# A change to a kernel

A Trainium2 kernel in raw Bass. Each change is traced through the code before it is run; then its result is given, and at the end why.

## The inputs

From the reference program:

~~~python
kernel_name = 'mk_prb_d1_jaxref_r4_e87aea'
_drawn_inputs = setup_inputs
def setup_inputs(seed: int=0):
    np.random.seed(seed)
    _w = jnp.asarray
    def _L0_attn_setup():
        import jax, jax.numpy as jnp
        import numpy as np
        B, S, D = (2, 512, 256)
        H = 16
        DK = 256
        DV = 256
        EPS = 1e-05
        key = jax.random.key(seed)
        k1, k2, k3, k4 = jax.random.split(key, 4)
        x = jax.random.normal(k1, (B, S, D), dtype=jnp.float32)
        Wq = jax.random.normal(k2, (DK, D), dtype=jnp.float32) * 0.02
        Wk = jax.random.normal(k3, (DK, D), dtype=jnp.float32) * 0.02
        Wv = jax.random.normal(k4, (DV, D), dtype=jnp.float32) * 0.02
        return {'x': x, 'Wq': Wq, 'Wk': Wk, 'Wv': Wv}
    _L0_attn_in = _L0_attn_setup()
    def _L0_ffn_setup():
        import jax, jax.numpy as jnp
        import numpy as np
        D_MODEL = 256
        HIDDEN = 1024
        NUM_EXPERTS = 8
        TOP_K = 2
        key = jax.random.key(seed)
        k_x, k_g, k_in, k_out = jax.random.split(key, 4)
        bound_in = 1.0 / HIDDEN
        bound_out = 1.0 / D_MODEL
        x = jax.random.normal(k_x, (2, 512, D_MODEL), dtype=jnp.float32)
        w_gate = jax.random.uniform(k_g, (NUM_EXPERTS, D_MODEL), dtype=jnp.float32, minval=-D_MODEL ** (-0.5), maxval=D_MODEL ** (-0.5))
        w_in = jax.random.uniform(k_in, (NUM_EXPERTS, HIDDEN, D_MODEL), dtype=jnp.float32, minval=-bound_in, maxval=bound_in)
        w_out = jax.random.uniform(k_out, (NUM_EXPERTS, D_MODEL, HIDDEN), dtype=jnp.float32, minval=-bound_out, maxval=bound_out)
        return {'x': x, 'w_gate': w_gate, 'w_in': w_in, 'w_out': w_out}
    _L0_ffn_in = _L0_ffn_setup()
    _d = {'L0_attn_x': _L0_attn_in['x'], 'L0_attn_Wq': _L0_attn_in['Wq'], 'L0_attn_Wk': _L0_attn_in['Wk'], 'L0_attn_Wv': _L0_attn_in['Wv'], 'L0_ffn_w_gate': _L0_ffn_in['w_gate'], 'L0_ffn_w_in': _L0_ffn_in['w_in'], 'L0_ffn_w_out': _L0_ffn_in['w_out']}
    _x0 = _d['L0_attn_x']
    _d['L0_attn_x'] = jax.random.normal(jax.random.fold_in(jax.random.key(seed), 1), (4, 1024, 256), dtype=_x0.dtype)
    del _x0
    return _d
def setup_inputs(seed=0):
    import zlib
    import numpy as np
    out = dict(_drawn_inputs(seed))
    spreads = {}
    factors = {'L0_attn_Wq': 8.0,
     'L0_attn_Wk': 8.0,
     'L0_attn_Wv': 8.0,
     'L0_ffn_w_gate': 22.411,
     'L0_ffn_w_in': 8.0,
     'L0_ffn_w_out': 8.0}
    for name, (base, spread) in spreads.items():
        noise = np.random.default_rng([zlib.crc32(name.encode()), seed]).standard_normal(out[name].shape)
        drawn = base * np.exp(spread * noise) if base else spread * noise
        out[name] = jnp.asarray(drawn.astype(out[name].dtype))
    for name, factor in factors.items():
        out[name] = (out[name] * factor).astype(out[name].dtype)
    return out
~~~

## The kernel

This version passes the check below. Parts that the changes do not touch are left out, as marked.

~~~python
import concourse.bass as bass
from concourse import mybir
from contextlib import ExitStack
FP32 = mybir.dt.float32
FP32R = mybir.dt.float32r
BF16 = mybir.dt.bfloat16
ALU = mybir.AluOpType
ACT = mybir.ActivationFunctionType
AX = mybir.AxisListType
P = 128
EPS = 1e-5
BIG = 3e38
def attention_and_experts(nc, x, wq_t, wk_t, wv_t, wg_t, w_in, w_out_t, out):
    BATCH, S, D = x.shape
    T = BATCH * S
    NT = T // P
    KT = D // P
    HEADS = 16
    DH = D // HEADS
    NB = HEADS * BATCH
    TB = T // NB
    G = D // DH
    POS = TB * G
    NKT = POS // P
    HALF = POS // 2
    TC = 4
    CH = TC * P
    NC = T // CH
    BC = CH // TB
# ... lines 30 to 39 stand in the diff
    EARLY = BATCH - 1
    Y1 = NT - NKT
# ... lines 42 to 52 stand in the diff
            return ctx.enter_context(nc.sbuf_tensor(name, shape, dt))
        def sem(name, n=None):
            if n is None:
                return ctx.enter_context(nc.semaphore(name))
            return [ctx.enter_context(nc.semaphore(f"{name}{i}")) for i in range(n)]
        acc = sb("acc", [P, NT, D])
        xn = sb("xn", [P, NT, D])
# ... lines 60 to 66 left out
        onesm = sb("onesm", [P, P])
        xnc = sb("xnc", [P, 2, TC, D])
        xth = sb("xth", [P, 2, KT, CH], FP32R)
# ... lines 70 to 73 left out
        part = sb("part", [P, 4, TC])
# ... lines 75 to 80 left out
        zero = sb("zero", [P, 8])
        spare = sb("spare", [P, 2, TC, D])
# ... lines 83 to 93 left out
        first = sb("first", [P, NT])
# ... lines 95 to 102 left out
        wp = sb("wp", [P, 4, POS])
        win = [wp[:, 2 * s, :].rearrange("p (h d) -> p h d", h=HU) for s in range(2)]
# ... lines 105 to 122 stand in the diff
        ystat = sb("ystat", [P, NT, 6])
        bmv = sb("bmv", [P, BATCH, 2])
        dev2 = sb("dev2", [P, BATCH])
        bmean = sb("bmean", [P, BATCH, 2])
# ... lines 127 to 129 left out
        ps = ctx.enter_context(nc.psum_tensor("ps", [P, 8, 512], FP32))
        XT_BANK = (0, 1)
        QK_BANK = (2, 3, 2, 3)
# ... lines 133 to 142 stand in the diff
        stats_done = sem("stats_done")
        part_done = sem("part_done")
# ... lines 145 to 154 left out
        xt_stored = sem("xt_stored", 2)
# ... lines 156 to 158 left out
        v_ready = sem("v_ready", 2)
# ... lines 160 to 164 left out
        gap_done = sem("gap_done")
        gexp_done = sem("gexp_done")
# ... lines 167 to 176 stand in the diff
        mh_done = sem("mh_done")
        ml_done = sem("ml_done")
        xtt_in = sem("xtt_in", XS)
        y_ready = sem("y_ready", E // 2)
        ff_added = sem("ff_added", E // 2)
        ff_sum = sem("ff_sum")
        att_const = sem("att_const")
# ... lines 184 to 199 stand in the diff
        ystat_done = sem("ystat_done")
        fin_d = sem("fin_d")
        fin_pe = sem("fin_pe")
        fin_pool = sem("fin_pool")
        zd_done = sem("zd_done")
# ... lines 205 to 217 stand in the diff
                       v_d[bass.ds(n * TB, TB), o, :])
        block = ctx.enter_context(nc.Block())
        @block.sync
        def _(sp):
# ... lines 222 to 224 left out
            def load_weights(e, s):
# ... lines 226 to 229 left out
                rows = bass.ds(e * HID + s * HU * P, HU * P)
# ... lines 231 to 257 left out
            for h in range(2):
                load_weights(E - 1, h)
            for p in range(2):
                sp.wait_ge(xt_stored[p], 32 * NC // 2)
# ... lines 262 to 310 stand in the diff
                sp.wait_ge(o_done, i + 1)
                sp.dma_start(out_v[:, TC * c + t:TC * c + t + n, :], outs[p][:, t:t + n]).then_inc(o_out[p], 16)
            for p in range(4):
                sp.wait_ge(o_out[p], 16 * sum(slot == p for _, slot, _, _ in pieces))
        @block.gpsimd
        def _(pool):
# ... lines 317 to 325 left out
            with pool.Fori(0, NC // 2) as k:
                for p in range(2):
                    c = 2 * k + p
                    pool.wait_ge(mv_done, 2 * (c + 1))
                    nc.gpsimd.tensor_tensor(veps[:], var[:], epst[:, 0:TC], ALU.add).then_inc(veps_done, 1)
                    pool.wait_ge(veps_done, c + 1)
                    nc.gpsimd.tensor_tensor(rstd[:], veps[:], mhalf[:, 0:TC], ALU.pow).then_inc(rstd_done, 1)
                    pool.wait_ge(xn_done, TC * (c + 1))
# ... lines 334 to 360 stand in the diff
                                        xn[:, bass.ds(pair, 1), :].rearrange("p o d -> p (o d)"),
# ... lines 362 to 379 stand in the diff
                                        mhalf[:, 0:entries.stop - entries.start], ALU.pow).then_inc(fin_pool, 1)
            batch_rstd(0, slice(0, EARLY))
            residual(NB // 2 - 1)
            batch_rstd(1, slice(EARLY, BATCH))
        @block.scalar
        def _(act):
# ... lines 386 to 444 left out
                    chunk(2 * k + p, (k + p, 1 - p))
            chunk(NC - 2, (NC // 2 - 1, 1))
# ... lines 447 to 453 stand in the diff
                                  [:, :, bass.ds(c * CH + b * TB, TB)]).then_inc(dq_in[p], 16)
# ... lines 455 to 470 stand in the diff
            for p in range(2):
                act.wait_ge(xn_saved[p], NC // 2)
            act.wait_ge(ml_done, KT * E)
# ... lines 474 to 478 left out
                split_qk(2 * k + 1, 1, k)
# ... lines 480 to 510 stand in the diff
                first_tile = EARLY * TPB + TC * p
                for h in range(2):
                    t = slice(h * TC // 2, (h + 1) * TC // 2)
                    nc.scalar.activation(xnc[:, p, t], xn[:, first_tile + t.start:first_tile + t.stop, :], ACT.Identity,
                                         bias=bshift[:, EARLY:BATCH], scale=brstd[:, EARLY:BATCH]).then_inc(z_done, 1)
# ... lines 516 to 522 stand in the diff
                for t in range(TC):
                    nc.vector.bn_stats(st[:, t, :], acc[:, bass.ds(TC * c + t, 1), :].rearrange("p o d -> p (o d)")
# ... lines 525 to 605 left out
            def add_experts(t, banks):
                tile = acc[:, bass.ds(t, 1), :].rearrange("p o d -> p (o d)")
                for j in banks:
                    dve.wait_ge(y_ready[j], t + 1)
                    for h, total in enumerate((tile, odd[:])):
# ... lines 611 to 617 left out
                        else:
                            nc.vector.scalar_tensor_tensor(out=total, in0=product, scalar=gate, in1=total,
                                                           op0=ALU.mult, op1=ALU.add).then_inc(ff_added[j], 1)
                if banks[-1] == E // 2 - 1:
                    dve.wait_ge(ff_added[-1], 2 * t + 2)
# ... lines 623 to 683 stand in the diff
                    last_aggr = nc.vector.bn_aggr(bmv[:, b, :], ystat[:, b * TPB:(b + 1) * TPB, :].rearrange("p t s -> p (t s)"))
                last_aggr.then_inc(fin_d, 1)
            def deviations(part, entries):
                n = entries.stop - entries.start
                dve.wait_ge(fin_pe, 2 * part + 1)
                nc.vector.tensor_copy(bmean[:, entries], ps[:, 2 * part, 0:2 * n].rearrange("p (b s) -> p b s", s=2)
                                      ).then_inc(fin_d, 1)
                dve.wait_ge(fin_d, 7 * part + 2)
                nc.vector.tensor_tensor(dev2[:, entries], bmv[:, entries, 0], bmean[:, entries, 0],
                                        ALU.subtract).then_inc(fin_d, 1)
                dve.wait_ge(fin_d, 7 * part + 3)
                nc.vector.tensor_tensor(dev2[:, entries], dev2[:, entries], dev2[:, entries], ALU.mult).then_inc(fin_d, 1)
            def variances(part, entries):
                dve.wait_ge(fin_pe, 2 * part + 2)
                nc.vector.tensor_tensor(bvar[:, entries], bmean[:, entries, 1],
                                        ps[:, 2 * part + 1, 0:entries.stop - entries.start], ALU.add).then_inc(fin_d, 1)
                dve.wait_ge(fin_d, 7 * part + 5)
                nc.vector.tensor_scalar(bvar[:, entries], bvar[:, entries], EPS, None, ALU.add).then_inc(fin_d, 1)
                dve.wait_ge(fin_pool, part + 1)
                nc.vector.scalar_tensor_tensor(out=bshift[:, entries], in0=bmean[:, entries, 0], scalar=-1.0,
# ... lines 704 to 712 stand in the diff
            dve.wait_ge(ff_sum, NT)
            dve.wait_ge(fin_d, 7)
            for c in range(EARLY * NC // BATCH):
# ... lines 716 to 718 left out
                nc.vector.tensor_scalar(xnc[:, p], xn[:, TC * c:TC * (c + 1), :], brstd[:, b:b + 1], bshift[:, b:b + 1],
                                        ALU.mult, ALU.add).then_inc(zd_done, 1)
                dve.wait_ge(zd_done, c + 1)
# ... lines 722 to 728 stand in the diff
            deviations(1, late)
            variances(1, late)
# ... lines 731 to 740 left out
        def _(pe):
            def transposes(c, k, p):
                pe.wait_ge(xn_done, TC * (c + 1))
                pe.wait_ge(xtl_done, KT * c)
                for kt in range(KT):
                    for t in range(TC):
                        last = nc.tensor.transpose(ps[:, XT_BANK[kt], t * P:(t + 1) * P],
                                                   xnc[:, p, t, kt * P:(kt + 1) * P], ident[:])
                    last.then_inc(xt_psum[p], 1)
            def project_qk(c, p):
                pe.wait_ge(xtl_done, KT * (c + 1))
                for o in range(4):
                    pe.wait_ge(qk_evac, 4 * c + o - 1 if o > 1 else 4 * c)
                    products = [(w, v, kt) for w, v in ((wqkh, xth), (wqkh, xtl), (wqkl, xth)) for kt in range(KT)]
                    for i, (w, v, kt) in enumerate(products):
                        last = nc.tensor.matmul(ps[:, QK_BANK[o], :], w[:, o // 2, kt, (o % 2) * P:(o % 2 + 1) * P],
                                                v[:, p, kt, :], start=i == 0, stop=i == len(products) - 1)
                    last.then_inc(qk_ready, 1)
            def project_v(c, p, t):
# ... lines 760 to 763 left out
                for i, (x_t, w, kt) in enumerate(products):
                    last = nc.tensor.matmul(ps[:, bank, 0:D + E], x_t[:, p, kt, t * P:(t + 1) * P], w[:, kt, :],
                                            start=i == 0, stop=i == len(products) - 1)
                last.then_inc(v_ready[t % 2], 1)
            def expert_product(e, s):
# ... lines 769 to 771 left out
                for dh in range(KT):
                    for h in range(HU):
                        last = nc.tensor.matmul(ps[:, M_BANK[dh], 0:D], win[s][:, h, dh * P:(dh + 1) * P],
# ... lines 775 to 801 left out
            def y_bank(t, slot, j):
                pe.wait_ge(ff_added[j], 2 * t)
                products = [(v, m, kt) for kt in range(KT) for v, m in ((xtth, mth), (xtth, mtl), (xttl, mth))]
                for i, (v, m, kt) in enumerate(products):
                    last = nc.tensor.matmul(ps[:, Y_BANK[j], :], v[:, slot, kt, :],
# ... lines 807 to 810 left out
            for h in range(2):
                pe.wait_ge(v_evac[h], 2 * NC)
                pe.wait_ge(lg_evac[h], 2 * NC)
            with pe.Fori(0, Y1 // XS) as k:
                for slot in range(XS):
# ... lines 816 to 855 stand in the diff
                    pe.wait_ge(fin_d, 7 * part + 1)
                    nc.tensor.matmul(ps[:, 2 * part, 0:2 * n], onesm[:], bmv[:, entries, :].rearrange("p b s -> p (b s)"),
                                     start=True, stop=True).then_inc(fin_pe, 1)
                else:
# ... lines 860 to 888 stand in the diff
                for qt in range(NKT):
                    t = Y1 + NKT // 2 * n + qt // 2
                    if qt % 2 == 0:
# ... lines 892 to 910 stand in the diff
def build(nc, arrays, out_shape):
    args = [nc.dram_tensor(name, a.shape, mybir.dt.from_np(a.dtype), kind="ExternalInput").ap()
# ... lines 913 to 935 left out
~~~

## The check

Each version is built for the chip and then run in the instruction-level simulator with its race detector on. The run must end, and the outputs must be finite and agree with the reference within bounds. A version can fail by a data race, a semaphore race, a deadlock, NaN or inf, wrong values, a read of memory that it has not written, or a refusal by the build. The simulator fills memory that was never written with NaN and refuses most reads of bytes that still belong to an earlier tile. The race detector takes semaphore waits and drains, with what follows from them, as order. Queue order serves between TensorE's matmuls and transposes, except in the row-tile case below; on another engine it does not order a compute instruction's write after an earlier compute instruction's read, whatever the distance. It also counts as data races, when nothing orders them, two engines on one PSUM bank and 32-partition quadrant, reads included; two matmuls from different row tiles of one tiling mode into one bank and quadrant; and two Pool instructions in which different Q7 cores both read or both write the same 16 partitions, the cores being counted from each operand's start partition. A wait on an engine's compute instruction covers its earlier compute instructions. Most reads of SBUF or PSUM bytes last written under another tensor's name are refused, padding included.

## Change 1, to the kernel above

~~~diff
--- before.py
+++ after.py
@@ -30,10 +30,10 @@
     E, HID, _ = w_in.shape
     HU = HID // 2 // P
     VW = DH + 1
-    TERMS_Q = (0, 1, 2, 0, 1, 0)
-    TERMS_K = (0, 0, 0, 1, 1, 2)
-    FR = DH * len(TERMS_Q)
-    SR = FR + 3
+    TERMS = 3
+    FR = DH * TERMS
+    SR = FR + 2
+    ROWS = P // 2
     SLOTS = 4
     TPB = NT // BATCH
     XS = 4
@@ -42,11 +42,11 @@
     x_v = x.rearrange("a (t p) d -> p (a t) d", p=P)
     out_v = out.rearrange("a (t p) d -> p (a t) d", p=P)
     qk_d = nc.dram_tensor("qk_d", [2, KT * P, T], FP32, kind="Internal").ap()
-    third_d = nc.dram_tensor("third_d", [2, 3, NB * DH, POS], BF16, kind="Internal").ap()
+    feat_d = nc.dram_tensor("feat_d", [2, 2, NB * DH, POS], FP32, kind="Internal").ap()
     xth_d = nc.dram_tensor("xth_d", [KT, P, T], FP32, kind="Internal").ap()
     xtl_d = nc.dram_tensor("xtl_d", [KT, P, T], FP32, kind="Internal").ap()
     v_d = nc.dram_tensor("v_d", [T, 2, NKT * VW], FP32, kind="Internal").ap()
-    max_d = nc.dram_tensor("max_d", [2, P, 32], BF16, kind="Internal").ap()
+    max_d = nc.dram_tensor("max_d", [2, P, 32], FP32, kind="Internal").ap()
     ctx = ExitStack()
     with ctx:
         def sb(name, shape, dt=FP32):
@@ -105,18 +105,16 @@
         wout = [wp[:, 2 * s + 1, :].rearrange("p (h d) -> p h d", h=HU) for s in range(2)]
         dqk = [stage[:].rearrange("p k t -> p (k t)"), xnc[:].rearrange("p f t d -> p (f t d)")]
         dq = [[a[:, f * POS:(f + 1) * POS] for f in range(2)] for a in dqk]
-        room = [wp[:, i, :] for i in range(4)] + [spare[:, i].rearrange("p t d -> p (t d)") for i in range(2)]
-        room = [r.bitcast(BF16)[:, h * POS:(h + 1) * POS] for r in room for h in range(2)]
-        third = [[room[6 * p + 3 * f:6 * p + 3 * f + 3] for f in range(2)] for p in range(2)]
+        hi = [[wp[:, 2 * p + f, :].bitcast(FP32R) for f in range(2)] for p in range(2)]
         outs = [spare[:, i] for i in range(2)]
         outs += [stage[:, 2 * i:2 * i + 2].rearrange("p k (t d) -> p (k t) d", d=D) for i in range(2)]
-        qf = sb("qf", [SR, SLOTS, POS], BF16)
-        kf = sb("kf", [SR, SLOTS, POS], BF16)
+        qf = sb("qf", [P, SLOTS, POS], FP32R)
+        kf = xth[:].rearrange("p a k t -> p (a k) t")
         vb = sb("vb", [P, 2, NKT, VW])
         negm = sb("negm", [P, 2, NKT])
-        mrest = sb("mrest", [P, 2, NKT])
-        mpart = sb("mpart", [P, 2, 32], BF16)
-        mt32 = sb("mt32", [P, 2, 32], BF16)
+        mhi = sb("mhi", [P, 2, NKT], FP32R)
+        mpart = sb("mpart", [P, 2, 32])
+        mt32 = sb("mt32", [P, 2, 32])
         ot = sb("ot", [P, 4, 2, TB])
         rden = sb("rden", [P, 4, 4])
         att = sb("att", [P, D])
@@ -133,10 +131,9 @@
         V_BANK = (5, 6)
         M_BANK = (4, 7)
         MAX_BANK = (0, 2)
-        ST_BANK = (4, 5)
+        ST_BANK = (4, 5, 7)
         Y_BANK = (4, 5, 6, 7)
         PV_BANK = 6
-        TR_BANK = 7
         w_small = sem("w_small")
         x_in = sem("x_in", 2)
         const_step = sem("const_step")
@@ -167,10 +164,8 @@
         gates_done = sem("gates_done")
         dq_in = sem("dq_in", 2)
         hi_done = sem("hi_done", 2)
-        r1_done = sem("r1_done", 2)
-        mid_done = sem("mid_done", 2)
         lo_done = sem("lo_done", 2)
-        third_out = sem("third_out", 4)
+        feat_out = sem("feat_out", 4)
         w_in_s = sem("w_in_s", 2)
         first_half = sem("first_half")
         m_ready = sem("m_ready")
@@ -184,16 +179,15 @@
         feat_in = sem("feat_in", SLOTS)
         vb_in = sem("vb_in", 2)
         st_ready = sem("st_ready", 2)
-        exp_done = sem("exp_done", 2)
-        pv_done = sem("pv_done", 4)
+        exp_done = sem("exp_done")
+        pv_done = sem("pv_done")
         pv_evac = sem("pv_evac")
-        max_ready = sem("max_ready", 2)
-        max_done = sem("max_done", 2)
+        turn_ready = sem("turn_ready")
+        turn_done = sem("turn_done")
         msplit = sem("msplit")
         mt_done = sem("mt_done")
         mrow_out = sem("mrow_out", 2)
         mrow_in = sem("mrow_in", SLOTS)
-        tr_done = sem("tr_done")
         rden_done = sem("rden_done")
         norm_done = sem("norm_done")
         y_done = sem("y_done")
@@ -205,13 +199,29 @@
         z_done = sem("z_done")
         o_done = sem("o_done")
         o_out = sem("o_out", 4)
+        max_turn, row_turn = {}, {}
+        def next_turn():
+            return len(max_turn) + len(row_turn)
+        for n in range(2):
+            for qt in range(NKT):
+                max_turn[n, qt] = next_turn()
+        for n in range(NB):
+            for qt in range(NKT):
+                if n + 2 < NB:
+                    max_turn[n + 2, qt] = next_turn()
+                if qt == 4 and n % 2 == 0 and n > 0:
+                    row_turn[n // 2 - 1] = next_turn()
+        row_turn[NB // 2 - 1] = next_turn()
         def feature_loads(n):
             block_rows = bass.ds(n * DH, DH)
-            for first_row, terms in ((0, 3), (3, 2), (5, 1)):
-                rows = slice(first_row * DH, (first_row + terms) * DH)
-                yield qf, rows, third_d[0, 0:terms, block_rows, :]
-                yield kf, rows, third_d[1, first_row // 2 if terms < 3 else 0, block_rows, :
-                                        ].unsqueeze(0).to_broadcast([terms, DH, POS])
+            for half in range(2):
+                first = half * ROWS
+                keys = slice(half * HALF, (half + 1) * HALF)
+                yield (qf, slice(first, first + 2 * DH), slice(0, POS),
+                       feat_d[0, 0, block_rows, :].unsqueeze(0).to_broadcast([2, DH, POS]))
+                yield qf, slice(first + 2 * DH, first + FR), slice(0, POS), feat_d[0, 1, block_rows, :]
+                yield kf, slice(first, first + 2 * DH), slice(0, HALF), feat_d[1, 0:2, block_rows, keys]
+                yield kf, slice(first + 2 * DH, first + FR), slice(0, HALF), feat_d[1, 0, block_rows, keys]
         def value_loads(n, par):
             for o in range(2):
                 yield (vb[o * TB:(o + 1) * TB, par].rearrange("p k v -> p (k v)"),
@@ -262,49 +272,48 @@
             with sp.Fori(1, Y1 // XS) as k:
                 for slot in range(XS):
                     next_xt(XS * k + slot, slot)
-            def features(n, slot):
-                for dst, rows, source in feature_loads(n):
-                    sp.dma_start(dst[rows, slot, :], source).then_inc(feat_in[slot], 16)
-            def values(n, par):
+            def features(n):
+                slot = n % SLOTS
+                for dst, rows, columns, source in feature_loads(n):
+                    sp.dma_start(dst[rows, slot, columns].bitcast(FP32), source).then_inc(feat_in[slot], 16)
+            def values(n):
+                par = n % 2
                 for dst, source in value_loads(n, par):
                     sp.dma_start(dst, source).then_inc(vb_in[par], 16)
-            def max_rows(slot, par, nth, gen_in, gen_slot):
-                sp.wait_ge(mt_done, nth + 1)
-                sp.wait_ge(mrow_in[(slot + 2) % SLOTS], 16 * gen_in)
+            def max_rows(n):
+                slot, par = n % SLOTS, n % 2
+                sp.wait_ge(mt_done, n + 1)
+                if n >= 2:
+                    before = n - 2
+                    sp.wait_ge(mrow_in[before % SLOTS], 32 * (before // SLOTS + 1))
                 sp.dma_start(max_d[par], mt32[:, par]).then_inc(mrow_out[par], 16)
-                sp.wait_ge(mrow_out[par], 16 * (gen_slot + 1))
-                for c in range(3):
-                    sp.dma_start(qf[FR + c:FR + c + 1, slot, :].rearrange("o (t q r) -> o t q r", q=4, r=32),
-                                 max_d[par].rearrange("(q c t) r -> c t q r", q=4, c=4)[c:c + 1]
+                sp.wait_ge(mrow_out[par], 16 * (n // 2 + 1))
+                for half in range(2):
+                    first = half * ROWS + FR
+                    sp.dma_start(qf[first:first + 2, slot, :].bitcast(FP32).rearrange("c (t q r) -> c t q r", q=4, r=32),
+                                 max_d[par].rearrange("(q c t) r -> c t q r", q=4, c=4)[0:2]
                                  ).then_inc(mrow_in[slot], 16)
+            sp.wait_ge(att_const, 2)
             for f in range(2):
-                sp.wait_ge(third_out[f], 48)
+                sp.wait_ge(feat_out[f], 32)
             for t in range(Y1, NT):
                 if t - Y1 < SLOTS:
-                    features(t - Y1, t - Y1)
+                    features(t - Y1)
                 next_xt(t, t % XS)
             sp.wait_ge(v_stored, 16 * NC)
-            values(0, 0)
-            max_rows(0, 0, 0, 0, 0)
-            for s in third_out:
-                sp.wait_ge(s, 48 * NC // 2)
-            def step(i, u):
-                n = SLOTS * i + u
-                sp.wait_ge(pv_done[3], 2 * n)
-                values(n + 1, (u + 1) % 2)
-                m = u + 1
-                max_rows(m % SLOTS, m % 2, n + 1, 3 * (i if u == 0 else i + (m - 2) // SLOTS + 1),
-                         2 * i + m // 2)
-            def step_features(i, u):
-                for h in range(2):
-                    sp.wait_ge(st_ready[h], NKT * (SLOTS * i + u + 1))
-                features(SLOTS * i + u + SLOTS, u)
-            with sp.Fori(0, NB // SLOTS - 1) as i:
-                for u in range(SLOTS):
-                    step(i, u)
-                    step_features(i, u)
-            for u in range(SLOTS - 1):
-                step(NB // SLOTS - 1, u)
+            values(0)
+            max_rows(0)
+            for s in feat_out:
+                sp.wait_ge(s, 32 * NC // 2)
+            for n in range(NB - 1):
+                if n:
+                    sp.wait_ge(pv_done, NKT * n)
+                values(n + 1)
+                max_rows(n + 1)
+                if n + SLOTS < NB:
+                    for half in range(2):
+                        sp.wait_ge(st_ready[half], NKT * (n + 1))
+                    features(n + SLOTS)
             pieces = [(c, c % 4, 0, TC) for c in range(EARLY * NC // BATCH)]
             pieces += [(c, c % 4, h * TC // 2, TC // 2) for c in range(EARLY * NC // BATCH, NC) for h in range(2)]
             for i, (c, p, t, n) in enumerate(pieces):
@@ -334,27 +343,25 @@
                     nc.gpsimd.tensor_tensor(xn[:, bass.ds(TC * c, TC), :], xnc[:, p],
                                             zero[:, 0:TC].unsqueeze(2).to_broadcast([P, TC, D]),
                                             ALU.add).then_inc(xn_saved[p], 1)
+            for p in range(2):
+                pool.wait_ge(v_ready[p], 2 * NC)
+                pool.wait_ge(xt_stored[p], 32 * NC // 2)
+            nc.gpsimd.memset(kf.bitcast(FP32), 1.0).then_inc(att_const, 1)
             with pool.Fori(0, NC // 2) as k:
                 for p in range(2):
                     for f in range(2):
                         pool.wait_ge(hi_done[f], 2 * k + p + 1)
-                        nc.gpsimd.tensor_tensor(dq[p][f], dq[p][f], third[p][f][0], ALU.subtract).then_inc(r1_done[f], 1)
-                    for f in range(2):
-                        pool.wait_ge(mid_done[f], 2 * k + p + 1)
-                        nc.gpsimd.tensor_tensor(third[p][f][2], dq[p][f], third[p][f][1],
-                                                ALU.subtract).then_inc(lo_done[f], 1)
-            def max_thirds(nth, par, gen):
-                for s in range(2):
-                    pool.wait_ge(max_done[s], 4 * (nth + 1))
-                pool.wait_ge(mt_done, nth - 1 if not isinstance(nth, int) else max(nth - 1, 0))
-                c0, c1, c2 = (mpart[:, par, 8 * c:8 * c + 8] for c in range(3))
-                nc.gpsimd.tensor_tensor(c0, negm[:, par], zero[:], ALU.add).then_inc(msplit, 1)
-                pool.wait_ge(msplit, 4 * nth + 1)
-                nc.gpsimd.tensor_tensor(mrest[:, par], negm[:, par], c0, ALU.subtract).then_inc(msplit, 1)
-                pool.wait_ge(msplit, 4 * nth + 2)
-                nc.gpsimd.tensor_tensor(c1, mrest[:, par], zero[:], ALU.add).then_inc(msplit, 1)
-                pool.wait_ge(msplit, 4 * nth + 3)
-                nc.gpsimd.tensor_tensor(c2, mrest[:, par], c1, ALU.subtract).then_inc(msplit, 1)
+                        nc.gpsimd.tensor_tensor(dq[p][f], dq[p][f], hi[p][f].bitcast(FP32), ALU.subtract).then_inc(lo_done[f], 1)
+            def max_halves(n):
+                par = n % 2
+                pool.wait_ge(turn_done, max_turn[n, NKT - 1] + 1)
+                if n >= 2:
+                    pool.wait_ge(mt_done, n - 1)
+                nc.gpsimd.tensor_tensor(mhi[:, par], negm[:, par], zero[:], ALU.add).then_inc(msplit, 1)
+                pool.wait_ge(msplit, 3 * n + 1)
+                nc.gpsimd.tensor_tensor(mpart[:, par, 0:NKT], mhi[:, par].bitcast(FP32), zero[:], ALU.add).then_inc(msplit, 1)
+                nc.gpsimd.tensor_tensor(mpart[:, par, NKT:2 * NKT], negm[:, par], mhi[:, par].bitcast(FP32),
+                                        ALU.subtract).then_inc(msplit, 1)
             def residual(pair):
                 pool.wait_ge(norm_done, pair + 1)
                 nc.gpsimd.tensor_tensor(xn[:, bass.ds(pair, 1), :].rearrange("p o d -> p (o d)"),
@@ -362,18 +369,13 @@
                                         att[:], ALU.add).then_inc(y_done, 1)
             for p in range(2):
                 pool.wait_ge(xn_saved[p], NC // 2)
-            max_thirds(0, 0, 0)
-            max_thirds(1, 1, 0)
-            def pair_of_steps(j, residuals=True, maxima=True):
-                if residuals:
-                    residual(j - 1)
-                if maxima:
-                    max_thirds(2 * j + 2, 0, j + 1)
-                    max_thirds(2 * j + 3, 1, j + 1)
-            pair_of_steps(0, residuals=False)
-            with pool.Fori(1, NB // 2 - 1) as j:
-                pair_of_steps(j)
-            pair_of_steps(NB // 2 - 1, maxima=False)
+            max_halves(0)
+            max_halves(1)
+            for n in range(2, NB):
+                if n % 2 == 0 and n >= 4:
+                    residual(n // 2 - 2)
+                max_halves(n)
+            residual(NB // 2 - 2)
             def batch_rstd(part, entries):
                 pool.wait_ge(fin_d, 7 * part + 6)
                 nc.gpsimd.tensor_tensor(brstd[:, entries], bvar[:, entries],
@@ -447,7 +449,7 @@
             chunk(NC - 1)
             def load_qk(c, p, gen):
                 for f in range(2):
-                    act.wait_ge(third_out[2 * p + f], 48 * gen)
+                    act.wait_ge(feat_out[2 * p + f], 32 * gen)
                 for b in range(BC):
                     act.dma_start(dqk[p][b * DH:(b + 1) * DH].rearrange("d (g t) -> d g t", t=TB),
                                   qk_d.rearrange("f (g d) t -> d (f g) t", d=DH)
@@ -455,16 +457,11 @@
             def split_qk(c, p, gen):
                 act.wait_ge(dq_in[p], 16 * BC * (gen + 1))
                 for f in range(2):
-                    nc.scalar.copy(third[p][f][0], dq[p][f]).then_inc(hi_done[f], 1)
+                    nc.scalar.copy(hi[p][f], dq[p][f]).then_inc(hi_done[f], 1)
                 for f in range(2):
-                    act.wait_ge(r1_done[f], c + 1)
-                    nc.scalar.copy(third[p][f][1], dq[p][f]).then_inc(mid_done[f], 1)
-                for f in range(2):
-                    act.wait_ge(mid_done[f], c + 1)
                     act.wait_ge(lo_done[f], c + 1)
-                    for r in range(3):
-                        act.dma_start(third_d[f, r, bass.ds(c * P, P), :], third[p][f][r]
-                                      ).then_inc(third_out[2 * p + f], 16)
+                    for r, half in enumerate((hi[p][f].bitcast(FP32), dq[p][f])):
+                        act.dma_start(feat_d[f, r, bass.ds(c * P, P), :], half).then_inc(feat_out[2 * p + f], 16)
             act.wait_ge(gap_done, 1)
             nc.scalar.activation(ex[:], gap[:], ACT.Exp).then_inc(gexp_done, 1)
             act.wait_ge(stage_out, 16 * NC)
@@ -480,31 +477,30 @@
             load_qk(NC - 1, 1, NC // 2 - 1)
             split_qk(NC - 2, 0, NC // 2 - 1)
             split_qk(NC - 1, 1, NC // 2 - 1)
-            for s in third_out:
-                act.wait_ge(s, 48 * NC // 2)
-            def exps(n, kt):
-                for h in range(2):
-                    act.wait_ge(pv_done[kt % 4], 2 * n + kt // 4)
-                    act.wait_ge(st_ready[h], NKT * n + kt + 1)
-                    nc.scalar.activation(wp[:, kt % 4, h * HALF:(h + 1) * HALF], ps[:, ST_BANK[h], :],
-                                         ACT.Exp).then_inc(exp_done[h], 1)
-            def pv_out_at(i, u):
-                n = SLOTS * i + u
-                act.wait_ge(pv_done[3], 2 * n + 2)
-                act.wait_ge(tr_done, 2 * i + u // 2)
-                nc.scalar.copy(ot[:, :, u % 2, :], ps[:, PV_BANK, 0:4 * TB].rearrange("p (g t) -> p g t", t=TB)
+            for s in feat_out:
+                act.wait_ge(s, 32 * NC // 2)
+            def exps(n, j, h):
+                unit = NKT * n + 2 * j + h
+                for b in range(2):
+                    act.wait_ge(st_ready[b], unit + 1)
+                    used = NKT * n + 2 * j + b - 4
+                    if h == 0 and used >= 0:
+                        act.wait_ge(pv_done, used + 1)
+                    nc.scalar.activation(wp[:, j % 2 * 2 + b, h * HALF:(h + 1) * HALF], ps[:, ST_BANK[(2 * unit + b) % 3], :],
+                                         ACT.Exp).then_inc(exp_done, 1)
+            def pv_out(n):
+                act.wait_ge(pv_done, NKT * (n + 1))
+                if n >= 2:
+                    act.wait_ge(turn_ready, row_turn[n // 2 - 1] + 1)
+                nc.scalar.copy(ot[:, :, n % 2, :], ps[:, PV_BANK, 0:4 * TB].rearrange("p (g t) -> p g t", t=TB)
                                ).then_inc(pv_evac, 1)
-            def step(i, u, before=True):
-                for kt in range(NKT):
-                    exps(SLOTS * i + u, kt)
-                    if kt == 2 and before:
-                        pv_out_at(i if u else i - 1, (u - 1) % SLOTS)
-            for u in range(SLOTS):
-                step(0, u, before=u > 0)
-            with act.Fori(1, NB // SLOTS) as i:
-                for u in range(SLOTS):
-                    step(i, u)
-            pv_out_at(NB // SLOTS - 1, SLOTS - 1)
+            for n in range(NB):
+                for j in range(NKT // 2):
+                    exps(n, j, 0)
+                    exps(n, j, 1)
+                    if j == 0 and n:
+                        pv_out(n - 1)
+            pv_out(NB - 1)
             act.wait_ge(fin_d, 14)
             for p in range(2):
                 act.wait_ge(o_done, EARLY * NC // BATCH)
@@ -516,7 +512,6 @@
         @block.vector
         def _(dve):
             nc.vector.memset(vstage[:, :, :, :, DH:VW], 1.0).then_inc(ones_done, 1)
-            nc.vector.memset(kf[FR:SR, :, :], 1.0).then_inc(att_const, 1)
             nc.vector.memset(mpart[:], 0.0).then_inc(att_const, 1)
             def layernorm(c, k, p):
                 dve.wait_ge(x_in[p], 16 * (k + 1))
@@ -623,61 +618,51 @@
                     nc.vector.tensor_tensor(tile, tile, odd[:], ALU.add).then_inc(ff_sum, 1)
             with dve.Fori(0, Y1) as t:
                 add_experts(t, range(E // 2))
-            def maxima(nth, slot_gen, par, qt):
-                if qt == 0 and slot_gen is not None:
-                    dve.wait_ge(msplit, slot_gen)
-                dve.wait_ge(max_ready[qt % 2], 4 * nth + qt // 2 + 1)
-                b = MAX_BANK[qt % 2]
-                nc.vector.tensor_reduce(negm[:, par, qt:qt + 1], ps[:, b:b + 2, :].rearrange("p b c -> p (b c)"),
-                                        AX.X, ALU.max, negate=True).then_inc(max_done[qt % 2], 1)
-            def max_transpose(nth, par, gen):
-                dve.wait_ge(msplit, 4 * (nth + 1))
-                dve.wait_ge(mrow_out[par], 16 * gen)
-                nc.vector.transpose(mt32[:, par], mpart[:, par]).then_inc(mt_done, 1)
-            o = ps[:, TR_BANK, :].rearrange("p (g c v) -> p g c v", g=4, c=4)
-            def denominators(pair):
-                dve.wait_ge(tr_done, pair + 1)
+            def maxima(n, qt):
+                turn = max_turn[n, qt]
+                if qt == 0 and n >= 2:
+                    dve.wait_ge(msplit, 3 * (n - 1))
+                dve.wait_ge(turn_ready, turn + 1)
+                b = MAX_BANK[turn % 2]
+                nc.vector.tensor_reduce(negm[:, n % 2, qt:qt + 1], ps[:, b:b + 2, :].rearrange("p b c -> p (b c)"),
+                                        AX.X, ALU.max, negate=True).then_inc(turn_done, 1)
+            def max_transpose(n):
+                dve.wait_ge(msplit, 3 * (n + 1))
+                if n >= 2:
+                    dve.wait_ge(mrow_out[n % 2], 16 * (n // 2))
+                nc.vector.transpose(mt32[:, n % 2], mpart[:, n % 2]).then_inc(mt_done, 1)
+            def normalise(pair):
+                turn = row_turn[pair]
+                o = ps[:, MAX_BANK[turn % 2], :].rearrange("p (g c v) -> p g c v", g=4, c=4)
+                dve.wait_ge(turn_ready, turn + 1)
                 nc.vector.reciprocal(rden[:], o[:, :, :, DH]).then_inc(rden_done, 1)
-            def normalise(pair):
                 dve.wait_ge(rden_done, pair + 1)
-                dve.wait_ge(y_done, pair)
+                if pair:
+                    dve.wait_ge(y_done, pair)
                 nc.vector.tensor_tensor(att[:].rearrange("p (c g d) -> p g c d", c=4, g=4), o[:, :, :, 0:DH],
                                         rden[:].unsqueeze(3).to_broadcast([P, 4, 4, DH]), ALU.mult
-                                        ).then_inc(norm_done, 1)
+                                        ).then_inc(turn_done, 1)
             def statistics(pair):
                 dve.wait_ge(y_done, pair + 1)
-                nc.vector.bn_stats(ystat[:, bass.ds(pair, 1), :].rearrange("p o s -> p (o s)"),
-                                   xn[:, bass.ds(pair, 1), :].rearrange("p o d -> p (o d)")).then_inc(ystat_done, 1)
-            def step(i, u, pair=None, has_max=True, has_rows=True):
-                n = SLOTS * i + u
-                for qt in range(NKT):
-                    if has_max:
-                        maxima(n + 2, 4 * (n + 1), u % 2, qt)
-                    if qt == 1 and has_rows:
-                        max_transpose(n + 1, (u + 1) % 2, 2 * i + (u + 1) // 2)
-                    if pair is not None and u % 2 == 0 and qt == 3:
-                        denominators(pair)
-                    if pair is not None and u % 2 == 0 and qt == 5:
-                        normalise(pair)
-                    if pair is not None and u % 2 == 1 and qt == 3:
-                        statistics(pair)
+                nc.vector.bn_stats(ystat[:, pair, :], xn[:, pair, :]).then_inc(ystat_done, 1)
             for n in range(2):
                 for qt in range(NKT):
                     add_experts(Y1 + NKT // 2 * n + qt // 2, range(qt % 2 * 2, qt % 2 * 2 + 2))
                     if n == 1 and qt == NKT - 1:
                         dve.wait_ge(ff_added[-1], 2 * NT)
                         nc.vector.memset(ps[:, PV_BANK, 0:POS // 4], 0.0).then_inc(att_const, 1)
-                    maxima(n, None, n, qt)
+                    maxima(n, qt)
                     if n == 1 and qt == 1:
-                        max_transpose(0, 0, 0)
-            for u in range(SLOTS):
-                step(0, u, pair=0 if u >= 2 else None)
-            with dve.Fori(1, NB // SLOTS - 1) as i:
-                for u in range(SLOTS):
-                    step(i, u, pair=2 * i + u // 2 - 1)
-            last = NB // SLOTS - 1
-            for u in range(2):
-                step(last, u, pair=2 * last - 1)
+                        max_transpose(0)
+            for n in range(NB - 2):
+                for qt in range(NKT):
+                    maxima(n + 2, qt)
+                    if qt == 1:
+                        max_transpose(n + 1)
+                    if n % 2 == 0 and n and qt == 4:
+                        normalise(n // 2 - 1)
+                    if n % 2 == 1 and n > 1 and qt == 1:
+                        statistics((n - 1) // 2 - 1)
             def aggregate(part, entries):
                 dve.wait_ge(ystat_done, TPB * entries.stop)
                 for b in range(entries.start, entries.stop):
@@ -704,9 +689,8 @@
                                                in1=brstd[:, entries], op0=ALU.mult, op1=ALU.mult).then_inc(fin_d, 1)
             early, late = slice(0, EARLY), slice(EARLY, BATCH)
             aggregate(0, early)
-            max_transpose(NB - 1, 1, NB // 2 - 1)
+            max_transpose(NB - 1)
             deviations(0, early)
-            denominators(NB // 2 - 2)
             normalise(NB // 2 - 2)
             variances(0, early)
             statistics(NB // 2 - 2)
@@ -722,7 +706,6 @@
                 if c >= 4:
                     dve.wait_ge(o_out[c % 4], 16)
                 nc.vector.tensor_tensor(outs[c % 4], xnc[:, p], acc[:, TC * c:TC * (c + 1), :], ALU.add).then_inc(o_done, 1)
-            denominators(NB // 2 - 1)
             normalise(NB // 2 - 1)
             statistics(NB // 2 - 1)
             aggregate(1, late)
@@ -816,40 +799,52 @@
                     pe.wait_ge(xtt_in[slot], 32 * (k + 1))
                     for j in range(E // 2):
                         y_bank(XS * k + slot, slot, j)
-            def max_scores(i, u, n, qt):
+            def half_rows(half, last):
+                return slice(half * ROWS, half * ROWS + last)
+            def free_turn(turn):
+                if turn >= 2:
+                    pe.wait_ge(turn_done, turn - 1)
+            def max_scores(n, qt):
+                u, turn = n % SLOTS, max_turn[n, qt]
                 if qt == 0:
-                    pe.wait_ge(feat_in[u], 96 * (i + 1))
-                pe.wait_ge(max_done[qt % 2], 4 * n + qt // 2)
-                for h in range(2):
-                    last = nc.tensor.matmul(ps[:, MAX_BANK[qt % 2] + h, :], qf[0:FR, u, qt * P:(qt + 1) * P],
-                                            kf[0:FR, u, h * HALF:(h + 1) * HALF], start=True, stop=True)
-                last.then_inc(max_ready[qt % 2], 1)
-            def scores(i, u, n, kt):
-                if kt == 0:
-                    pe.wait_ge(mrow_in[u], 48 * (i + 1))
-                for h in range(2):
-                    pe.wait_ge(exp_done[h], NKT * n + kt)
-                    nc.tensor.matmul(ps[:, ST_BANK[h], :], kf[0:SR, u, kt * P:(kt + 1) * P],
-                                     qf[0:SR, u, h * HALF:(h + 1) * HALF], start=True, stop=True
-                                     ).then_inc(st_ready[h], 1)
-            def sum_values(n, par, gen, kt):
-                if kt == 0:
-                    pe.wait_ge(vb_in[par], 32 * (gen + 1))
-                    pe.wait_ge(pv_evac, n)
-                for h in range(2):
-                    pe.wait_ge(exp_done[h], NKT * n + kt + 1)
-                for j in range(4):
-                    last = nc.tensor.matmul(ps[32 * j:32 * j + VW, PV_BANK, 0:POS // 4], vb[:, par, kt, :],
-                                            wp[:, kt % 4, j * (POS // 4):(j + 1) * (POS // 4)],
-                                            start=kt == 0, stop=kt == NKT - 1, tile_position=(0, 32 * j))
-                last.then_inc(pv_done[kt % 4], 1)
+                    pe.wait_ge(feat_in[u], 128 * (n // SLOTS + 1))
+                free_turn(turn)
+                for half in range(2):
+                    rows = half_rows(half, FR)
+                    last = nc.tensor.matmul(ps[:, MAX_BANK[turn % 2] + half, :], qf[rows, u, qt * P:(qt + 1) * P],
+                                            kf[rows, u, :], start=True, stop=True)
+                last.then_inc(turn_ready, 1)
+            def scores(n, j, h):
+                u, unit = n % SLOTS, NKT * n + 2 * j + h
+                if j == 0 and h == 0:
+                    pe.wait_ge(mrow_in[u], 32 * (n // SLOTS + 1))
+                if unit:
+                    pe.wait_ge(exp_done, 2 * unit - 1)
+                for half in range(2):
+                    rows = half_rows(half, SR)
+                    nc.tensor.matmul(ps[:, ST_BANK[(2 * unit + half) % 3], :], kf[rows, u, j * P:(j + 1) * P],
+                                     qf[rows, u, h * HALF:(h + 1) * HALF], start=True, stop=True
+                                     ).then_inc(st_ready[half], 1)
+            def sum_values(n, j, b):
+                if j == 0 and b == 0:
+                    pe.wait_ge(vb_in[n % 2], 32 * (n // 2 + 1))
+                    if n:
+                        pe.wait_ge(pv_evac, n)
+                pe.wait_ge(exp_done, 2 * (NKT * n + 2 * j + 1) + b + 1)
+                for c in range(4):
+                    last = nc.tensor.matmul(ps[32 * c:32 * c + VW, PV_BANK, 0:POS // 4], vb[:, n % 2, j + b * NKT // 2, :],
+                                            wp[:, j % 2 * 2 + b, c * (POS // 4):(c + 1) * (POS // 4)],
+                                            start=j == 0 and b == 0, stop=j == NKT // 2 - 1 and b == 1,
+                                            tile_position=(0, 32 * c))
+                last.then_inc(pv_done, 1)
             def to_token_rows(pair):
+                turn = row_turn[pair]
                 pe.wait_ge(pv_evac, 2 * pair + 2)
-                pe.wait_ge(norm_done, pair)
+                free_turn(turn)
                 for g in range(4):
-                    last = nc.tensor.transpose(ps[:, TR_BANK, g * P:(g + 1) * P],
+                    last = nc.tensor.transpose(ps[:, MAX_BANK[turn % 2], g * P:(g + 1) * P],
                                                ot[:, g].rearrange("p b t -> p (b t)"), ident[:])
-                last.then_inc(tr_done, 1)
+                last.then_inc(turn_ready, 1)
             def mean_over_partitions(part, entries, which):
                 n = entries.stop - entries.start
                 if which == 0:
@@ -860,29 +855,6 @@
                     pe.wait_ge(fin_d, 7 * part + 4)
                     nc.tensor.matmul(ps[:, 2 * part + 1, 0:n], onesm[:], dev2[:, entries], start=True, stop=True
                                      ).then_inc(fin_pe, 1)
-            def step(i, u, pair=None, before=True, has_max=True):
-                n = SLOTS * i + u
-                for kt in range(0, NKT, 2):
-                    scores(i, u, n, kt)
-                    if has_max:
-                        for t in (kt, kt + 1):
-                            max_scores(i + (u + 2) // SLOTS, (u + 2) % SLOTS, n + 2, t)
-                    late = not has_max and kt != 2
-                    if not late:
-                        scores(i, u, n, kt + 1)
-                    if kt == 2 and not before:
-                        pe.wait_ge(att_const, 3)
-                    if u == 2 and not has_max and kt in (2, 6):
-                        mean_over_partitions(0, slice(0, EARLY), kt // 6)
-                    for t in (kt - 2, kt - 1):
-                        if late and t == kt - 1:
-                            scores(i, u, n, kt + 1)
-                        if kt:
-                            sum_values(n, u % 2, 2 * i + u // 2, t)
-                        elif before:
-                            sum_values(n - 1, (u - 1) % 2, 2 * i + (u - 1) // 2, NKT + t)
-                    if kt == 2 and pair is not None:
-                        to_token_rows(pair)
             pe.wait_ge(qk_evac, 4 * NC)
             pe.wait_ge(att_const, 2)
             for n in range(2):
@@ -892,19 +864,26 @@
                         pe.wait_ge(xtt_in[t % XS], 32 * (t // XS + 1))
                     for j in range(qt % 2 * 2, qt % 2 * 2 + 2):
                         y_bank(t, t % XS, j)
-                    max_scores(0, n, n, qt)
-            for j in range(2):
+                    max_scores(n, qt)
+            for j in range(E // 2):
                 pe.wait_ge(ff_added[j], 2 * NT)
-            for u in range(SLOTS):
-                step(0, u, pair=0 if u == 2 else None, before=u > 0)
-            with pe.Fori(1, NB // SLOTS - 1) as i:
-                for u in range(SLOTS):
-                    step(i, u, pair=2 * i + u // 2 - 1 if u % 2 == 0 else None)
-            last_i = NB // SLOTS - 1
-            for u in range(SLOTS):
-                step(last_i, u, pair=2 * last_i + u // 2 - 1 if u % 2 == 0 else None, has_max=u < 2)
-            for t in (NKT - 2, NKT - 1):
-                sum_values(NB - 1, 1, NB // 2 - 1, t)
+            pe.wait_ge(att_const, 3)
+            for n in range(NB):
+                for j in range(NKT // 2):
+                    for h in range(2):
+                        scores(n, j, h)
+                        if n + 2 < NB:
+                            max_scores(n + 2, 2 * j + h)
+                        if j == 2 and h == 0 and n % 2 == 0 and n:
+                            to_token_rows(n // 2 - 1)
+                        if n == NB - 2 and j in (1, 3) and h == 0:
+                            mean_over_partitions(0, slice(0, EARLY), j // 2)
+                        if j:
+                            sum_values(n, j - 1, h)
+                        elif n:
+                            sum_values(n - 1, NKT // 2 - 1, h)
+            for b in range(2):
+                sum_values(NB - 1, NKT // 2 - 1, b)
             to_token_rows(NB // 2 - 1)
             for which in range(2):
                 mean_over_partitions(1, slice(EARLY, BATCH), which)
~~~

### Trace

**Step 1. The hunks in order.**
- Terms: six bf16 terms become three FP32R terms, so FR=48 and SR=50, with ROWS=64.
- DRAM: `third_d` becomes `feat_d`, and `max_d` becomes FP32.
- SBUF: `hi` lies over `wp`, `kf` over `xth`, `qf` is FP32R, and `mhi` replaces `mrest`.
- PSUM: ST_BANK is (4, 5, 7) and TR_BANK goes away.
- Semaphores: `feat_out`, `turn_ready` and `turn_done` arrive. `max_ready`, `max_done`, `tr_done`, `r1_done` and `mid_done` go. `norm_done` stays declared.
- Tables: `max_turn`, `row_turn` and a new `feature_loads`.
- SP: unrolled loops with new counts.
- Pool: `kf` memset, `max_halves`.
- ACT: `hi` split, `exps` by unit, `pv_out`.
- DVE: `maxima`, `max_transpose`, and `normalise` merged with the denominators.
- PE: two row halves, turn banks, `sum_values` per (j, b), `to_token_rows` in a turn bank.

**Step 2. Sizes.** T=4096, NT=32, NC=8, NB=64, POS=1024, HALF=512, NKT=8, BATCH=4, EARLY=3. `qf` takes 4·1024·4 = 16384 bytes per partition, and the old `qf` and `kf` together took 2·4·1024·2 = 16384. `mpart` and `mt32` add 256 bytes in all, and `mhi` equals `mrest`. The full total cannot be formed and the growth is small.

**Step 3. `kf` over `xth`.** Could the memset hit bytes still being read? Pool waits for `v_ready[p] >= 16` and `xt_stored[p] >= 128`. `v_ready` gets two increments per chunk on each p, so 16 is the full count; the stores give 32 per chunk, four chunks per p. The place of the last `project_qk` against the last `project_v` is left out. SP's `sp.wait_ge(att_const, 2)` puts the feature DMAs after the memset. The third increment of `att_const` needs all y products, whose last loads SP issues only after that wait, so a count of 2 has one meaning.

**Step 4. Feature counts and algebra.** Each half yields four loads, eight in all, so 128 per block matches `128 * (n // SLOTS + 1)`. Q rows are hi, hi, lo and K rows are hi, lo, hi: the three leading products. Rows 48 and 49 of each half are ones in `kf` and max hi/lo in `qf`. Two row DMAs give 32, which `scores` waits for. Both sides of the DMAs are viewed as FP32, so HWDGE casts nothing.

**Step 5. Score banks and row tiles.** Global index g = 2·unit + half uses bank g%3. The earlier user of 2u+1 is 2u−2, whose exp is count 2u−1, exactly the wait `2 * unit - 1`. Unit 1 waits for 1, unit 2 for 3, and the last unit, 511, for 1021. Bank changes between row halves are therefore separated by an ACT wait that itself followed `st_ready`.

**Step 6. `wp` reuse.** At unit (n, j, 0), `used = 8n + 2j + b - 4`. For n=0, j=2, b=0 it is 0, so the wait is `pv_done >= 1`, the product of slot 0. PE issues that product at j=1, h=0, before the scores of j=2. This closes.

**Step 7. Turn order.** Turns 0..15 are the first two blocks. PE places `to_token_rows(n//2-1)` after the maximum with qt=4, and DVE calls `normalise(n // 2 - 1)` after `maxima(n+2, 4)`. The first row turn: before n=2, qt=4 there are 16+16+5 = 37 turns, so `row_turn[0]` = 37 and it uses MAX_BANK[1] = 2. DVE waits for `turn_ready >= 38`, and its multiply increments `turn_done`. The counters agree.

**Step 8. The `att` handshake.** What does Pool wait for before it adds `att`? The kept line in `residual` is `pool.wait_ge(norm_done, pair + 1)`. The old multiply ended in `.then_inc(norm_done, 1)`; the new one ends in `).then_inc(turn_done, 1)`. The diff prints that as the replacement, and no other printed line increments `norm_done`. In the passing code the old multiply supplied one increment per pair, which is just the count that `pair + 1` wants. The left-out lines are common to both versions, and an extra increment there would have let Pool read `att` early in the old one. In the new version `norm_done` stays at 0.

**Step 9. Following it by hand.** Pool runs `max_halves(0)`, `(1)`, `(2)`, `(3)`. At n=4 it calls `residual(0)` and waits for `norm_done >= 1`, which never arrives. `msplit` stops at 12. DVE in its trip n=3 passes `maxima(5, 0)` only if `dve.wait_ge(msplit, 3 * (n - 1))` with n=5, that is 12, is met: it is. After `maxima(5, 1)` comes `max_transpose(4)`, which waits for `msplit >= 15`. It blocks, so `mt_done` stays at 4. SP's `max_rows(4)` needs `mt_done >= 5` and blocks. PE's `scores(4, 0, 0)` needs `mrow_in[0] >= 64` and blocks, and ACT starves for `st_ready`. All five engines stop, on every schedule.

**Step 10. Remaining place: the final means.** At n=62 the first mean writes bank 0. `row_turn[30]` = 512 + 30 = 542 is even, so `to_token_rows(30)` also writes bank 0. Between them PE waits for `vb_in[0]`, `pv_evac`, `turn_done >= 541` and exps, none of which covers DVE's copy of `ps[:, 0, ...]` in `deviations(0, early)`. The wait `fin_d >= 4` comes only at j=3. That is an unordered read against a write, but it lies at block 62.

**Step 11. Other waits of removed blocks.** PE's old `norm_done` wait became `free_turn`, and ACT's `tr_done` wait became `turn_ready, row_turn[n // 2 - 1] + 1`. Both have producers. Only Pool's wait lost its source.

**Step 12. Weighing.** Two faults stand. The bank 0 race needs execution to reach block 62. The missing `norm_done` increment stops Pool at block 4 whatever the timing, so the race is not reached. The forecast is a hang, with a small reservation for a static complaint about another access met earlier.

Verdict before the run: it deadlocks (chance of passing: 2 in 100).

### Result

The version deadlocked.

~~~text
DeadlockException: Deadlock detected!
simulate(): machine quiescent with 43 timeline(s) still parked — deadlock:
  core 0 I-1592: parked on SemWait { wait: SyncWait { sync_type: semaphore, id: 187, ant_name: Some("norm_done"), wait_mode: sem_ge_imm, wait_value: Some(1), wait_reg: None }, receive_overhead_ns: 35 }
  core 0 I-2713: parked on SemWait { wait: SyncWait { sync_type: semaphore, id: 171, ant_name: Some("st_ready0"), wait_mode: sem_ge_imm, wait_value: Some(30), wait_reg: None }, receive_overhead_ns: 8 }
  core 0 I-345: parked on SemWait { wait: SyncWait { sync_type: semaphore, id: 179, ant_name: Some("mt_done"), wait_mode: sem_ge_imm, wait_value: Some(5), wait_reg: None }, receive_overhead_ns: 0 }
  core 0 I-6021: parked on SemWait { wait: SyncWait { sync_type: semaphore, id: 178, ant_name: Some("msplit"), wait_mode: sem_ge_imm, wait_value: Some(15), wait_reg: None }, receive_overhead_ns: 11 }
  core 0 I-8649: parked on SemWait { wait: SyncWait { sync_type: semaphore, id: 177, ant_name: Some("turn_done"), wait_mode: sem_ge_imm, wait_value: Some(44), wait_reg: None }, receive_overhead_ns: 29 }
[cut]
~~~

## Trying a fix

Steps 8 and 9 found it: `norm_done >= 1` is Pool's `residual(0)`; `msplit` 15 and `mt_done` 5 follow. PE stops earlier than forecast, at turn 45 (`turn_done` 44). `residual` needs its row turn's `turn_done`; step 10's bank 0 rewrite needs `fin_d >= 2` in front.

~~~diff
--- before.py
+++ after.py
@@ -364,5 +364,5 @@
                                         ALU.subtract).then_inc(msplit, 1)
             def residual(pair):
-                pool.wait_ge(norm_done, pair + 1)
+                pool.wait_ge(turn_done, row_turn[pair] + 1)
                 nc.gpsimd.tensor_tensor(xn[:, bass.ds(pair, 1), :].rearrange("p o d -> p (o d)"),
                                         xn[:, bass.ds(pair, 1), :].rearrange("p o d -> p (o d)"),
@@ -876,4 +876,6 @@
                             max_scores(n + 2, 2 * j + h)
                         if j == 2 and h == 0 and n % 2 == 0 and n:
+                            if n == NB - 2:
+                                pe.wait_ge(fin_d, 2)
                             to_token_rows(n // 2 - 1)
                         if n == NB - 2 and j in (1, 3) and h == 0:
~~~

DVE counts turns in table order, so `row_turn[pair] + 1` covers the multiply that writes `att`: 38 for pair 0, 544 for pair 31. The wait for `fin_d >= 2` follows the first mean on PE, and `deviations` needs nothing later from PE, so it adds no cycle. It puts the bank 0 copy before `to_token_rows(30)`. The risk is a fault beyond block 4, in left-out lines or in FP32R accuracy; the counts traced through block 63 make passing likely. Chance of passing: 84 in 100.

The patched version passed the check.

The run confirms that Pool's wait now has a source: the deadlock is gone and the check passes, though the patched version was not run on a chip. The patch cures the fault. No run tested the `fin_d` wait alone; by the code it closes the bank 0 race. By the code, writing the first means to banks 2 and 3 instead would also close that race (not run).

## Why change 1 failed

The rule comes from the code: a wait needs enough increments. In the earlier passing kernel, the multiply's `then_inc(norm_done, 1)` protected Pool's read of `att`; after the merge that increment is gone, and the patch lets the multiply's turn count do so.

A chip would hang too: the Trainium skill's page "Debugging Trainium Hangs" lists unsatisfiable semaphore waits as a cause of hangs (not run).

The trace in hindsight. Step 8 decided it, by pairing the kept wait with the replaced increment. It inferred that left-out lines hold no other source; the message supports that.

Step 9 is false on PE: "PE's `scores(4, 0, 0)` needs `mrow_in[0] >= 64` and blocks". PE stops in block 3, before `max_scores(5, 4)` can issue. Its Pool, DVE and SP values match the message.

Step 10's bank 0 race recounts correctly: 542 turns (0 to 541) precede DVE's copy, so the wait for 541 does not cover it. The deadlock came first, so no run showed the race; the patched version closes it with its `fin_d` wait.

To carry over. When a change merges several handshakes into one counter, list every remaining wait on each old semaphore and find its increment in the new code, including waits in unchanged context lines on other engines.
